# A change to a kernel

A Trainium2 kernel in raw Bass. Each change is traced through the code before it is run; then its result is given, and at the end why.

## The inputs

From the reference program:

~~~python
kernel_name = 'mk_adaln_d1_jaxref_r4_683526'
_drawn_inputs = setup_inputs
def setup_inputs(seed: int=0):
    np.random.seed(seed)
    _w = jnp.asarray
    def _L0_attn_setup():
        import jax, jax.numpy as jnp
        import numpy as np
        import math
        B, T, E = (1, 512, 256)
        H = 16
        D = E // H
        L = 64
        key = jax.random.key(seed)
        ks = jax.random.split(key, 7)
        s = lambda fan: 1.0 / math.sqrt(fan)
        return {'hidden_states': jax.random.normal(ks[0], (B, T, E), dtype=jnp.float32), 'Wq': jax.random.normal(ks[1], (E, E), dtype=jnp.float32) * s(E), 'Wk_down': jax.random.normal(ks[2], (L, E), dtype=jnp.float32) * s(E), 'Wv_down': jax.random.normal(ks[3], (L, E), dtype=jnp.float32) * s(E), 'q_to_latent': jax.random.normal(ks[4], (H, D, L), dtype=jnp.float32) * s(D), 'v_up': jax.random.normal(ks[5], (H, L, D), dtype=jnp.float32) * s(L), 'Wout': jax.random.normal(ks[6], (E, E), dtype=jnp.float32) * s(E)}
    _L0_attn_in = _L0_attn_setup()
    def _L0_ffn_setup():
        import jax, jax.numpy as jnp
        import numpy as np
        import math
        E = 16
        TOP_K = 2
        D = 256
        F = 1024
        SH = 512
        key = jax.random.key(seed)
        ks = jax.random.split(key, 10)
        s = lambda k, shape, fan: jax.random.normal(k, shape, jnp.float32) / np.sqrt(fan)
        return {'x': jax.random.normal(ks[0], (32, 64, D), jnp.float32), 'gate_w': s(ks[1], (E, D), D), 'up_w': s(ks[2], (E, F, D), D), 'up_b': s(ks[3], (E, F), D), 'gw': s(ks[4], (E, F, D), D), 'gb': s(ks[5], (E, F), D), 'down_w': s(ks[6], (E, D, F), F), 'down_b': s(ks[7], (E, D), F), 'sh_gate_w': s(ks[8], (SH, D), D), 'sh_up_w': s(ks[9], (SH, D), D), 'sh_down_w': s(jax.random.fold_in(key, 11), (D, SH), SH)}
    _L0_ffn_in = _L0_ffn_setup()
    _L0_c = _w((lambda *s: np.random.randn(*s).astype(np.float32) * 0.05)(8, 256))
    _L0_wmod = _w((lambda *s: np.random.randn(*s).astype(np.float32) * 0.05)(256, 6 * 256) * 256 ** (-0.5))
    _d = {'L0_attn_hidden_states': _L0_attn_in['hidden_states'], 'L0_attn_Wq': _L0_attn_in['Wq'], 'L0_attn_Wk_down': _L0_attn_in['Wk_down'], 'L0_attn_Wv_down': _L0_attn_in['Wv_down'], 'L0_attn_q_to_latent': _L0_attn_in['q_to_latent'], 'L0_attn_v_up': _L0_attn_in['v_up'], 'L0_attn_Wout': _L0_attn_in['Wout'], 'L0_ffn_gate_w': _L0_ffn_in['gate_w'], 'L0_ffn_up_w': _L0_ffn_in['up_w'], 'L0_ffn_up_b': _L0_ffn_in['up_b'], 'L0_ffn_gw': _L0_ffn_in['gw'], 'L0_ffn_gb': _L0_ffn_in['gb'], 'L0_ffn_down_w': _L0_ffn_in['down_w'], 'L0_ffn_down_b': _L0_ffn_in['down_b'], 'L0_ffn_sh_gate_w': _L0_ffn_in['sh_gate_w'], 'L0_ffn_sh_up_w': _L0_ffn_in['sh_up_w'], 'L0_ffn_sh_down_w': _L0_ffn_in['sh_down_w'], 'L0_c': _L0_c, 'L0_wmod': _L0_wmod}
    _x0 = _d['L0_attn_hidden_states']
    _d['L0_attn_hidden_states'] = jax.random.normal(jax.random.fold_in(jax.random.key(seed), 1), (8, 512, 256), dtype=_x0.dtype)
    del _x0
    return _d
def setup_inputs(seed=0):
    import zlib
    import numpy as np
    out = dict(_drawn_inputs(seed))
    spreads = {}
    factors = {'L0_ffn_up_b': 5.241, 'L0_ffn_gb': 5.091, 'L0_ffn_down_b': 6.25}
    for name, (base, spread) in spreads.items():
        noise = np.random.default_rng([zlib.crc32(name.encode()), seed]).standard_normal(out[name].shape)
        drawn = base * np.exp(spread * noise) if base else spread * noise
        out[name] = jnp.asarray(drawn.astype(out[name].dtype))
    for name, factor in factors.items():
        out[name] = (out[name] * factor).astype(out[name].dtype)
    return out
~~~

## The kernel

This version passes the check below. Parts that the changes do not touch are left out, as marked.

~~~python
from contextlib import ExitStack
import concourse.bass as bass
from concourse import mybir
ALU = mybir.AluOpType
ACT = mybir.ActivationFunctionType
F32 = mybir.dt.float32
F32R = mybir.dt.float32r
BF16 = mybir.dt.bfloat16
I32 = mybir.dt.int32
U32 = mybir.dt.uint32
NB = 8
T = 512
D = 256
NH = 16
DH = 16
NU = 16
NE = 16
F = 1024
SH = 512
CAP = 512
EPS = 1e-5
NEG = -1e30
ROW = D + NE + D
# ... lines 24 to 30 stand in the diff
        "outb": 0, "p0": 0, "p1": 1, "s2": 1, "h0": 1, "h1": 0, "s0": 1, "o0": 0, "o1": 1, "h2": 0, "h3": 1, "s1": 0}
ORDER = []
for _b in range(NB):
    for _m in range(4):
        ORDER.append(("glu", _b, _m))
# ... lines 36 to 45 stand in the diff
        return nc.dram_tensor(name, shape, dt).ap()
    def at(name, addr, shape, dt=F32):
        return nc.alloc_sbuf_tensor_at(name, shape, dt, offset=addr)
    held = ExitStack()
    def sem(name):
        return held.enter_context(nc.semaphore(name))
    def kn(src):
        return src.rearrange("(k p) n -> p k n", p=128)
    LB = held.enter_context(nc.psum_tensor("LB", [128, 1536], F32))
    MB = held.enter_context(nc.psum_tensor("MB", [128, 1536], F32))
    UB = held.enter_context(nc.psum_tensor("UB", [128, 512], F32))
    XB = held.enter_context(nc.psum_tensor("XB", [128, 512], F32))
    SPARE = (XB, UB)
    modD = dram("modD", [NB, 6, D])
    rdD = dram("rdD", [NU, 8, 512])
    hD = dram("hD", [NB, 128, 2, 2, 512])
    xD = dram("xD", [NB, 128, 4, D])
# ... lines 63 to 71 left out
    ubT = at("ubT", 20608, [128, NE, 8])
    gbT = at("gbT", 21120, [128, NE, 8])
# ... lines 74 to 106 left out
    NMh = [at(f"NMh{i}", 186144 + 512 * i, [16, 128], F32R) for i in range(2)]
    NMl = [at(f"NMl{i}", 187168 + 512 * i, [16, 128], F32R) for i in range(2)]
    junk = at("junk", 188192, [128, 1280], BF16)
    Us = [at(f"Us{i}", 190752 + 2048 * i, [128, 512]) for i in range(2)]
    P = [at(f"P{i}", 194848 + 5120 * i, [128, 1280]) for i in range(NP)]
    wor = at("wor", 70784, [128, 512])
    grr = at("grr", 72832, [128, 96])
    modS = at("modS", 73216, [NB, 6 * D])
    modA = at("modA", 79360, [NB, 2, D])
    modB = at("modB", 81408, [NB, 2, D])
    wqr = at("wqr", 194848, [128, 512])
    kdr = at("kdr", 196896, [64, 4, 256])
    WM = at("WM", 200992, [128, 2, 3 * 512])
    kd, vd, q2, vu = (kdr[:, i, :] for i in range(4))
    gr, cT, sT = grr[:, 0:32], grr[:, 32:48], grr[:, 64:80]
    iotab = at("iotab", 21632, [128, 128], BF16)
    S = at("S", 21888, [128, 512])
    jk = at("jk", 23936, [128, 512], BF16)
    EQ = at("EQ", 27008, [128, 512])
    SC = at("SC", 29056, [128, 512])
    GT = at("GT", 63360, [128, 512])
    PT = at("PT", 65408, [128, 512])
    sm = at("sm", 33152, [128, 16])
    si = at("si", 33216, [128, 4], I32)
    VB = at("VB", 67456, [128, 512])
    VR = at("VR", 69504, [128, 8])
    XG = [at(f"XG{i}", 21888 + 8448 * i, [128, 4, ROW]) for i in range(2)]
    WG0 = [at(f"WG0{p}", 38784 + 8192 * i, [128, 2, F], F32R) for i, p in enumerate("hl")]
    WU0 = [at(f"WU0{p}", 55168 + 8192 * i, [128, 2, F], F32R) for i, p in enumerate("hl")]
    OH = at("OH", 71552, [128, 32, 128], BF16)
    V4 = at("V4", 79744, [128, 4, 2, 512], BF16)
    R = at("R", 87936, [128, 512], BF16)
    IDX = [at(f"IDX{i}", 88960 + 32 * i, [128, 4], U32) for i in range(3)]
    sm2 = at("sm2", 89056, [128, 8])
    WG = [WG0, [at(f"WG1{p}", 91136 + 8192 * i, [128, 2, F], F32R) for i, p in enumerate("hl")]]
    WU = [WU0, [at(f"WU1{p}", 107520 + 8192 * i, [128, 2, F], F32R) for i, p in enumerate("hl")]]
    WR = [at("WR0", 123904, [128, 2048]), at("WR1", 140288, [128, 2048])]
    XT = [at("XT0", 132096, [128, 2, 2, 512], F32R), at("XT1", 148480, [128, 2, 2, 512], F32R)]
    WD = [at(f"WD{p}", 156672 + 8192 * i, [128, 8, D], F32R) for i, p in enumerate("hl")]
    SIL = [at(f"SIL{i}", 173056 + 2048 * i, [128, 512]) for i in range(2)]
    HF = [at(f"HF{i}", 177152 + 2048 * i, [128, 512]) for i in range(2)]
    HTh, HTl = at("HTh", 181248, [128, 8, 512], F32R), at("HTl", 197632, [128, 8, 512], F32R)
    EO = at("EO", 214016, [128, 4, D])
    tb = [at(f"tb{i}", 218112 + 1024 * i, [128, D]) for i in range(2)]
    DB = [at(f"DB{i}", 220160 + 1024 * i, [128, D]) for i in range(2)]
    XL = at("XL", 222208, [128, 4, D])
# ... lines 153 to 165 left out
    c_gt, c_tab, c_h2d, c_xd = (sem(n) for n in ("c_gt", "c_tab", "c_h2d", "c_xd"))
# ... lines 167 to 181 left out
    d_hf, d_cut, d_tb, d_eo, d_top, d_oh, d_idx, d_xt = (sem(n) for n in (
        "d_hf", "d_cut", "d_tb", "d_eo", "d_top", "d_oh", "d_idx", "d_xt"))
    (g_ks, g_fill, g_rs1, g_P, g_nf, g_hn, g_x2, g_rs2, g_h2, g_ht) = (sem(n) for n in (
        "g_ks", "g_fill", "g_rs1", "g_P", "g_nf", "g_hn", "g_x2", "g_rs2", "g_h2", "g_ht"))
# ... lines 186 to 209 left out
    def cut_of(p, j):
        kind = (p - 2) % 3 if p > 1 else None
        if p == 0:
            rv = WR[0][:, 1024 * (j // 2):1024 * (j // 2) + 1024].rearrange("p (k n) -> p k n", k=2)
            return (WG[1], WU[1])[j // 2], rv, slice(j % 2, j % 2 + 1), slice(0, SH)
        if p == 1 or kind == 2:
            k = 4 if p == 1 else 8
            return WD, WR[p % 2][:, 0:k * D].rearrange("p (k n) -> p k n", k=k), slice(2 * j, 2 * j + 2), slice(0, D)
        e_ = (p - 2) // 3
        rv = WR[p % 2][:, 0:2 * F].rearrange("p (k n) -> p k n", k=2)
        return (WG, WU)[kind][e_ % 2], rv, slice(j % 2, j % 2 + 1), slice(512 * (j // 2), 512 * (j // 2) + 512)
    def sync_program(e):
# ... lines 222 to 226 left out
        def load_gate_rows(b):
            e.dma_start(tab[b * T:(b + 1) * T, D + NE:ROW], modD[b, 5:6, :].broadcast_to([T, D])).then_inc(c_gt, 16)
        def stack(u, half):
# ... lines 230 to 235 left out
            hs = slice(4 * half, 4 * half + 4)
            for kind, dst in ((0, QS), (1, KS)):
                src = ST[2 * (u % 2) + kind]
                for r, part in enumerate((0, 1, 0) if kind == 0 else (0, 0, 1)):
                    e.dma_start(dst[base + 16 * r:base + 16 * r + 16, hs, :].bitcast(F32),
                                src[64 * half:64 * half + 64, part, :].bitcast(F32)).then_inc(c_stack[2 * (u % 2) + half], 16)
# ... lines 242 to 256 left out
        def store_x2(b):
            e.wait_ge(g_x2, 2 * b + 2)
            e.dma_start(xD[b], X[:, b % 4, :, :]).then_inc(c_xd, 16)
        def store_h2(b):
            e.wait_ge(g_h2, 2 * b + 2)
# ... lines 262 to 286 left out
        for u in range(NU):
            b, odd = u // 2, u % 2
            for k in range(8):
                if not odd:
                    if b >= 2 and k == 2:
                        store_x2(b - 2)
                    if b >= 2 and k == 5 and b + 2 < NB:
                        e.wait_ge(a_th, 2 * b - 2)
                        e.wait_ge(c_xd, 16 * (b - 1))
# ... lines 296 to 300 left out
                    e.wait_ge(d_mod, 1)
                    e.dma_start(modD.rearrange("b r d -> b (r d)"), modS[:]).then_inc(c_mod, 16)
                if (u, k) == (1, 2):
                    e.wait_ge(c_mod, 16)
                    load_bt(0)
                    load_bt(1)
                if k == 5 and u:
                    inverses(u - 1)
                if k == 4 and u + 2 < NU:
                    stack(u + 2, 0)
                if k == 6 and u:
                    spread_inverses(u - 1)
                if k == 5:
                    take_heads(u, 0)
                if k == 1 and u:
                    take_heads(u - 1, 1)
                if odd and b >= 2 and k == 4:
# ... lines 318 to 324 stand in the diff
                    e.dma_start(WR[0][:, 0:1024].rearrange("p (k n) -> p k n", k=2), kn(sg)).then_inc(c_wr[0], 16)
                    e.dma_start(WR[0][:, 1024:2048].rearrange("p (k n) -> p k n", k=2), kn(su)).then_inc(c_wr[0], 16)
                if (u, k) == (NU - 2, 7):
                    e.wait_ge(c_h2d, 16)
                    e.wait_ge(p_pv, 4 * (NB - 2) + 4)
                    e.dma_start(XT[0][:].bitcast(F32), hD[0]).then_inc(c_xt[0], 16)
        def load_xl(b):
            if b:
                e.wait_ge(d_eo, 4 * b)
            e.wait_ge(c_xd, 16 * (b + 1))
            e.dma_start(GBt[:], modD[b, 5:6, :].broadcast_to([128, D])).then_inc(c_gbt, 16)
            e.dma_start(XL[:], xD[b]).then_inc(c_xl, 16)
        def load_h(b):
            if b >= 2:
                e.wait_ge(p_up, n_glu(b - 2, 3))
            e.wait_ge(c_h2d, 16 * (b + 1))
            e.dma_start(XT[b % 2][:].bitcast(F32), hD[b]).then_inc(c_xt[b % 2], 16)
# ... lines 342 to 353 left out
        for w, (kind, b, i) in enumerate(ORDER):
            if w == 0:
                store_x2(NB - 2)
            if w == 3:
                store_h2(NB - 2)
            if w == 4:
                store_x2(NB - 1)
                store_split(NB - 2)
            if w == 6:
                store_h2(NB - 1)
            if w == W_TOPK:
                store_split(NB - 1)
            if kind == "glu" and i == 1 and b + 1 < NB:
                load_h(b + 1)
            if w == 12:
                e.wait_ge(d_top, 2)
                for k in range(4):
                    dst = tab.rearrange("(b k p) r -> k p b r", k=4, p=128)[k, :, :, D:D + NE]
                    e.dma_start(dst, PT[:, k * 128:(k + 1) * 128].rearrange("p (b e) -> p b e", e=NE)).then_inc(c_sco, 16)
            if w in range(14, 30, 2):
                load_gate_rows((w - 14) // 2)
            if w == 8:
                e.wait_ge(g_h2, 2 * NB)
                e.dma_start(VR[:], cpos[:, 512:520]).then_inc(c_pos, 16)
                e.dma_start(VB[:], cpos[:, 1024:1536]).then_inc(c_pos, 16)
            if w == W_LOAD:
                e.wait_ge(d_cut, n_cut(0))
                e.dma_start(WR[0][:].rearrange("p (k n) -> p k n", k=2), kn(gw[0])).then_inc(c_wr[0], 16)
                e.wait_ge(d_cut, n_cut(1))
                e.dma_start(WR[1][:].rearrange("p (k n) -> p k n", k=2), kn(uw[0])).then_inc(c_wr[1], 16)
            if kind == "down" and i == 1:
                store_out(b)
        def load_piece(p, src):
            e.wait_ge(d_cut, n_cut(p - 2))
            k = 8 if p % 3 == 1 else 2
            e.dma_start(WR[p % 2][:].rearrange("p (k n) -> p k n", k=k), kn(src)).then_inc(c_wr[p % 2], 16)
        def load_db(x_):
            if x_ >= 2:
                e.wait_ge(d_eo, n_edown(x_ - 2, 3))
            e.dma_start(DB[x_ % 2][:], db[x_:x_ + 1, :].broadcast_to([128, D])).then_inc(c_db[x_ % 2], 16)
        load_piece(piece_d(0), dw[0])
        load_db(0)
        for x_ in range(NE - 1):
# ... lines 397 to 403 left out
    def tensor_program(e):
# ... lines 405 to 430 left out
        def rows_by_weight(ps, lh, ll, wh, wl, i):
            for j in range(2):
                ts = slice((2 * i + j) * 128, (2 * i + j) * 128 + 128)
# ... lines 434 to 446 left out
        def h2T(b, c, name):
            e.wait_ge(g_h2, 2 * b + 2)
# ... lines 449 to 460 left out
        def maxima(u, k, pair=None):
# ... lines 462 to 464 left out
            for j, i in enumerate((1, 2, 0, 3)):
                if n and j != 2:
                    e.wait_ge(d_mx, 3 * (n - 1) + (1, 2, None, 3)[j])
                elif n == 0 and j == 0:
# ... lines 469 to 483 left out
        def main(u, k):
# ... lines 485 to 492 left out
            for j in (2, 1, 3, 0):
                if n == 0:
                    e.wait_ge(a_rows, 1)
                elif j in (2, 0) and not (last and k == 1):
# ... lines 497 to 508 left out
        def pv(u, g, part):
            b, c = u // 2, u % 2
            if part == 0:
# ... lines 512 to 515 left out
            for j in (2 * part, 2 * part + 1):
# ... lines 517 to 521 left out
            if part:
# ... lines 523 to 607 left out
        def topk_step(t):
            if t == 0:
                e.wait_ge(d_top, 1)
# ... lines 611 to 613 left out
            elif T_BIT <= t < T_SEL - 1:
                e.wait_ge(d_top, t + 1)
                e.matmul(XB[:, 0:1], Gm, cnt, start=True, stop=True).then_inc(p_top, 1)
            elif t == T_SEL:
                e.wait_ge(d_top, t + 1)
                e.matmul(XB[:, 1:2], Gm, cc, start=True, stop=True)
                e.matmul(XB[:, 2:3], Lm, PT[:, 511:512], start=True, stop=True).then_inc(p_top, 1)
            elif t == T_TIE:
                e.wait_ge(d_top, t + 1)
                e.matmul(XB[:, 3:4], Lm, PT[:, 511:512], start=True, stop=True).then_inc(p_top, 1)
            elif t == T_POS:
                e.wait_ge(d_top, t + 1)
# ... lines 626 to 639 left out
        def glu(n, m, wg, wu, xt, hook):
            i = m % 2
            ps = (LB, MB)[i]
            cs = slice(128 * m, 128 * m + 128)
# ... lines 644 to 653 left out
        def down(n, q, slots, g0, fs, piece=None):
            ps = (LB, MB)[q % 2][:, 1024:1280]
            ts = slice(128 * q, 128 * q + 128)
# ... lines 657 to 667 left out
        def index(x_):
            e.wait_ge(d_oh, 4 * x_ + 4)
            if x_:
                e.wait_ge(d_xt, 2 * x_)
            e.wait_ge(d_top, T_VAL + 3 if x_ else T_VAL + 1)
            for k in range(32):
                m = e.matmul(UB[:, 0:8], OH[:, k, :], V4[:].rearrange("p q v j -> p (q v) j")[:, :, k * 16 + x_],
                             start=(k == 0), stop=(k == 31))
            m.then_inc(p_idx, 1)
        def turn(x_, ck):
            if ck == 0:
                e.wait_ge(c_xg[x_ % 2], 64 * (x_ // 2 + 1))
                if x_:
                    e.wait_ge(d_xt, 2 * x_ - 1)
            else:
                e.wait_ge(d_idx, x_ + 1)
                if x_:
                    e.wait_ge(d_xt, 2 * x_)
            for q in range(4):
                m = e.transpose(SPARE[ck][:, q * 128:(q + 1) * 128], XG[x_ % 2][:, q, ck * 128:(ck + 1) * 128], ident)
            m.then_inc(p_turn, 1)
        e.wait_ge(a_p, 2 * 8 * NU)
        e.wait_ge(d_cut, n_cut(0))
        ticks[0] = -1000
        for w, (kind, b, i) in enumerate(ORDER):
            if w == 1:
                scores(NB - 3, "s2")
# ... lines 695 to 700 stand in the diff
                scores(NB - 2, "s1")
            if w == 6:
                h2T(NB - 1, 0, "h0")
                h2T(NB - 1, 1, "h1")
            if w == W_TOPK:
                ticks[0] = -5
            if w == W_INDEX:
                index(0)
            if w in (44, 45):
                turn(0, w - 44)
            if kind == "glu":
                if i == 0:
                    e.wait_ge(c_xt[b % 2], 16 * (b // 2 + 1))
                glu(n_glu(b, i) - 1, i, shG, shU, XT[b % 2], last_scores if w == 6 else tick)
            else:
                if b == 0 and i == 0:
                    e.wait_ge(d_cut, n_cut(1))
                for q in (2 * i, 2 * i + 1):
                    slots = [4 * (b % 2) + j for j in range(4)]
                    down(n_down(b, q) - 1, q, slots, 4 * b, (0, 1))
                    tick()
                    down(n_down(b, q) - 1, q, slots, 4 * b, (2, 3))
                    tick()
        for x_ in range(NE):
            nxt = x_ + 1 < NE
            e.wait_ge(d_xt, 2 * x_ + 2)
            for m_ in range(8):
# ... lines 728 to 734 stand in the diff
            slots, g0, d0 = list(range(8)), n_eglu(x_, 0) - 1, n_edown(x_, 0) - 1
            down(d0, 0, slots, g0, range(7), piece_d(x_))
            down(d0 + 1, 1, slots, g0, range(4))
            down(d0, 0, slots, g0, (7,))
            down(d0 + 1, 1, slots, g0, (4, 5, 6, 7))
            down(d0 + 2, 2, slots, g0, range(8))
            down(d0 + 3, 3, slots, g0, range(8))
    def scalar_program(e):
        def scale1(b, half):
            e.wait_ge(g_rs1, b + 1)
            if b:
                e.wait_ge(p_hT, 2 * b)
            for k in (2 * half, 2 * half + 1):
                m = e.activation(xh[:, k, :], X[:, b % 4, k, :], ACT.Identity, bias=nm1[:, k:k + 1], scale=rs[:, k:k + 1])
            m.then_inc(a_xh, 1)
        def hT(b, c, name):
            e.wait_ge(p_hT, 2 * b + c + 1)
# ... lines 752 to 782 left out
        def store_max(u, half):
# ... lines 784 to 787 left out
            for r, part in enumerate((NMh, NMl)):
                e.dma_start(QS[base + 48 + r:base + 49 + r, 4 * half:4 * half + 4, :].rearrange(
                    "p h (i t) -> p (h i) t", t=128).bitcast(F32), part[half][:].bitcast(F32)).then_inc(c_nm[half], 16)
# ... lines 791 to 810 left out
        def scale2(b, half):
            e.wait_ge(g_rs2, b + 1)
            if b:
                e.wait_ge(g_h2, 2 * b)
# ... lines 815 to 823 left out
        def cut(p, j):
            (wh, _), rv, ks, cs = cut_of(p, j)
            e.wait_ge(c_wr[p % 2], n_piece(p))
            if p == 0:
                e.wait_ge(p_v, 2 * NB)
                e.wait_ge(c_stack[0], 96 * (NU // 2))
                e.wait_ge(c_stack[1], 96 * (NU // 2))
            elif p in (piece_g(0), piece_u(0)):
                e.wait_ge(p_sc, NB)
                e.wait_ge(c_xd, 16 * NB)
            elif p > 1 and p % 3 == 1:
                e.wait_ge(p_down, n_edown((p - 4) // 3, 0) - 1)
            elif p > 1:
                e.wait_ge(p_up, n_eglu((p - 2) // 3 - 2, 7))
            e.activation(wh[:, ks, cs], rv[:, ks, cs], ACT.Copy).then_inc(a_cut, 1)
        late = []
        def flush():
            if late:
                n, slot, i, hfree = late.pop()
# ... lines 843 to 849 left out
        def glu(n, m, bias, slot, hfree):
# ... lines 851 to 856 left out
            late.append((n, slot, i, hfree))
# ... lines 858 to 882 left out
        for u in range(NU):
            b, odd = u // 2, u % 2
            new, new2, old, old2 = b + 1 < NB, b + 2 < NB, 1 <= b, 2 <= b
            for k in range(8):
# ... lines 887 to 902 left out
                    if k in (6, 7) and new:
                        qk(b + 1, 1, k - 6, ("q1", "k1")[k - 6])
                    if k == 2 and old:
                        split_heads(u - 2)
                    if k in (3, 4) and old2:
                        scale2(b - 2, k - 3)
                else:
                    if k == 1 and old2:
                        h2T(b - 2, 0, "h2a")
                    if k in (2, 3) and new:
                        vproj(b + 1, k - 2, f"v{k - 2}")
                    if k == 3 and old2:
                        h2T(b - 2, 1, "h2b")
                    if k == 3 and old:
                        split_heads(u - 2)
                    if k in (2, 4) and new2:
# ... lines 919 to 926 stand in the diff
            if w == 2:
                split_heads(NU - 1)
                scale2(NB - 2, 0)
# ... lines 930 to 939 stand in the diff
                h2T(NB - 1, 0, "h0")
                h2T(NB - 1, 1, "h1")
            if w == W_TOPK:
                e.wait_ge(d_lg, NB)
                e.wait_ge(c_xd, 16 * NB)
                e.activation(S[:], LG[:], ACT.Exp, scale=-1.0).then_inc(a_score, 1)
            if w in (44, 45):
                turn(0, w - 44)
            if kind == "glu":
                glu(n_glu(b, i) - 1, i, 0.0, 4 * (b % 2) + i, n_down(b - 2, 3) if b >= 2 else 0)
            elif b == NB - 1 and i == 0:
                flush()
            if w >= W_PIECES:
                j = w - W_PIECES
                cut(piece_g(0) + j // 4, j % 4)
        cut(piece_u(0), 2)
        cut(piece_u(0), 3)
        for x_ in range(NE):
            nxt = x_ + 1 < NE
            for m_ in range(8):
                glu(n_eglu(x_, m_) - 1, m_, gbT[:, x_, m_:m_ + 1], m_, n_edown(x_, 0) - 1)
                if m_ < 4:
                    cut(piece_d(x_), m_)
                if nxt and m_ >= 4:
                    cut(piece_g(x_ + 1), m_ - 4)
                if nxt and m_ >= 6:
                    turn(x_ + 1, m_ - 6)
            flush()
            if nxt:
                for j in range(4):
                    cut(piece_u(x_ + 1), j)
    def vector_program(e):
# ... lines 972 to 1091 left out
        for u in range(NU):
            b, odd = u // 2, u % 2
            new, new2, old, old2 = b + 1 < NB, b + 2 < NB, 1 <= b, 2 <= b
            for k in range(8):
# ... lines 1096 to 1132 left out
                    if k == 7 and old and new:
                        outproj(b - 1, 0, "outa")
                if (u, k) == (0, 2):
                    gates = modS[:].rearrange("p (a r d) -> p a r d", a=2, r=3)[:, :, 2, :]
                    e.wait_ge(a_rows, 1)
                    kept(e.scalar_tensor_tensor(out=modA[:], in0=gates, scalar=-1.0, in1=gates, op0=ALU.mult, op1=ALU.max))
                    kept(e.tensor_scalar(modB[:], gates, 0.0, 2.0, ALU.is_ge, ALU.mult))
                    settled()
                    e.tensor_scalar(modA[:], modA[:], 0.25, None, ALU.max)
                    kept(e.tensor_scalar(modB[:], modB[:], -1.0, None, ALU.add))
                    settled()
                    e.tensor_tensor(gates, modA[:], modB[:], ALU.mult)
                    e.tensor_scalar(modS[:, 4 * D:5 * D], modS[:, 4 * D:5 * D], 1.0, None, ALU.add).then_inc(d_mod, 1)
                if (u, k) == (0, 4):
                    split_weight("wo", wor[:])
                    grv = gr.rearrange("p (k n) -> p k n", k=2)
                    e.wait_ge(g_fill, 1)
# ... lines 1150 to 1157 stand in the diff
            e.tensor_tensor(xs, xs, tf[:], ALU.add).then_inc(g_x2, 1)
        def normalise(u):
            e.wait_ge(c_us[0], 32 * (u + 1))
            e.wait_ge(c_us[1], 32 * (u + 1))
            e.wait_ge(c_hd[u % 2], 16 * (u // 2 + 1))
            e.wait_ge(g_hn, u)
            e.tensor_tensor(nf[:], HT[u % 2][:], DN[u % 2][:], ALU.mult).then_inc(g_nf, 1)
        def split_heads(u):
            e.wait_ge(a_hn, u + 1)
            e.tensor_tensor(HNl[:, u % 2, :], nf[:], HNh[:, u % 2, :].bitcast(F32), ALU.subtract).then_inc(g_hn, 1)
        def shift2(b, half):
            ks = slice(2 * half, 2 * half + 2)
            e.wait_ge(a_th, 2 * b + half + 1)
            e.wait_ge(p_h2T, 2 * b)
            e.wait_ge(c_tab, 16 * b)
            kept(e.tensor_tensor(th[:, ks, :], th[:, ks, :], BT[b % 2][:, 2:3, :].broadcast_to([128, 2, D]), ALU.mult))
            settled()
            e.tensor_tensor(H2[:, ks, :], th[:, ks, :], BT[b % 2][:, 1:2, :].broadcast_to([128, 2, D]), ALU.add).then_inc(g_h2, 1)
# ... lines 1176 to 1184 left out
        def topk_step(t):
            if t == 0:
# ... lines 1187 to 1191 left out
                e.memset(cur, 1 << 29).then_inc(d_top, 1)
            elif t == 1:
                e.wait_ge(p_top, 1)
                e.tensor_copy(PT[:], UB[:]).then_inc(d_top, 1)
            elif t < T_SEL:
                n = 29 - (t - T_BIT)
                if n < 29:
# ... lines 1199 to 1204 left out
                    else:
                        e.tensor_tensor(cur, cur, drop, ALU.bitwise_xor).then_inc(d_top, 1)
                if n >= 0:
                    settled()
                    if n == 29:
                        e.wait_ge(d_top, 1)
                    e.tensor_scalar(jk[:], S[:], cur.bitcast(F32), None, ALU.is_ge, ALU.add, accum_out=cnt).then_inc(d_top, 1)
            elif t == T_SEL:
                kept(e.memset(SC[:], 0.0))
                e.wait_ge(d_top, T_SEL)
                e.tensor_scalar(GT[:], S[:], thr, None, ALU.is_gt, ALU.add, accum_out=cc)
# ... lines 1216 to 1218 left out
                e.tensor_tensor_scan(PT[:], EQ[:], SC[:], 0.0, ALU.add, ALU.add).then_inc(d_top, 1)
            elif t == T_TIE:
                e.wait_ge(p_top, T_SEL - 1)
# ... lines 1222 to 1224 left out
                kept(e.tensor_scalar(PT[:], PT[:], offe, need, ALU.add, ALU.is_le))
                settled()
                kept(e.tensor_tensor(EQ[:], EQ[:], PT[:], ALU.mult))
                settled()
                kept(e.tensor_tensor(GT[:], GT[:], EQ[:], ALU.add))
                settled()
                e.tensor_tensor_scan(PT[:], GT[:], SC[:], 0.0, ALU.add, ALU.add).then_inc(d_top, 1)
            elif t == T_POS:
                e.wait_ge(p_top, T_SEL)
                kept(e.tensor_copy(offs, XB[:, 3:4]))
                settled()
                e.scalar_tensor_tensor(out=EQ[:], in0=PT[:], scalar=offs, in1=GT[:], op0=ALU.add, op1=ALU.mult).then_inc(d_top, 1)
            elif t == T_VAL:
                e.wait_ge(p_top, T_SEL + 1)
                kept(e.tensor_scalar(PT[:], UB[:], -1.0, None, ALU.add))
                settled()
                e.wait_ge(c_pos, 32)
                e.wait_ge(c_h2d, 16 * NB)
                e.wait_ge(c_tab, 16 * NB)
                rows(slice(0, 1), d_own)
                own[0] += 1
                values(slice(0, 1))
            elif t in (T_HOT, T_HOT + 1):
                if t == T_HOT:
# ... lines 1249 to 1258 stand in the diff
            p_, g_ = of(PT[:], es), of(GT[:], es)
            kept(e.tensor_scalar(g_, p_, 128.0, None, ALU.is_ge))
            for v_ in (256.0, 384.0):
                settled()
                kept(e.scalar_tensor_tensor(out=g_, in0=p_, scalar=v_, in1=g_, op0=ALU.is_ge, op1=ALU.add))
            settled()
            e.scalar_tensor_tensor(out=of(R[:], es), in0=g_, scalar=-128.0, in1=p_, op0=ALU.mult, op1=ALU.add).then_inc(done, 1)
        def values(es):
            for q in range(4):
                e.tensor_scalar(of(V4[:, q, 0, :], es), of(GT[:], es), float(q), VR[:, 0:1], ALU.is_equal, ALU.mult)
                m = e.scalar_tensor_tensor(out=of(V4[:, q, 1, :], es), in0=of(GT[:], es), scalar=float(q), in1=of(VB[:], es),
                                           op0=ALU.is_equal, op1=ALU.mult)
            m.then_inc(d_top, 1)
        def tick():
            ticks[0] += 1
            if ticks[0] > 0 and ticks[0] % 3 == 0:
                topk_step(ticks[0] // 3)
        def onehot(x_, part):
            ks = slice(8 * part, 8 * part + 8)
            rv = R[:].rearrange("p (k e) -> p k e", e=NE)[:, ks, x_:x_ + 1].broadcast_to([128, 8, 128])
            if x_:
                e.wait_ge(p_idx, x_)
            e.tensor_tensor(OH[:, ks, :], rv, iotab[:].unsqueeze(1).broadcast_to([128, 8, 128]), ALU.is_equal).then_inc(d_oh, 1)
        def index(x_):
            e.wait_ge(p_idx, x_ + 1)
            if x_ >= 3:
                e.wait_ge(c_xg[(x_ - 3) % 2], 64 * ((x_ - 3) // 2 + 1))
                e.wait_ge(c_scat, 64 * (x_ - 2))
            kept(e.tensor_copy(sm2[:], UB[:, 0:8]))
            settled()
            sv = sm2[:].rearrange("p (q v) -> p q v", v=2)
            e.scalar_tensor_tensor(out=IDX[x_ % 3][:], in0=sv[:, :, 1], scalar=128.0, in1=sv[:, :, 0], op0=ALU.mult,
                                   op1=ALU.add).then_inc(d_idx, 1)
        def turn(x_, ck):
            e.wait_ge(a_xt, 2 * x_ + ck + 1)
            e.tensor_tensor(XT[x_ % 2][:, 1, ck, :], SPARE[ck][:], XT[x_ % 2][:, 0, ck, :].bitcast(F32), ALU.subtract).then_inc(d_xt, 1)
        def glu(n, m, bias):
            i = m % 2
            e.wait_ge(p_up, n + 1)
            e.wait_ge(a_sil, n + 1)
            if n >= 2:
                e.wait_ge(g_ht, n - 1)
            e.scalar_tensor_tensor(out=HF[i][:], in0=(LB, MB)[i][:, 512:1024], scalar=bias, in1=SIL[i][:], op0=ALU.add,
                                   op1=ALU.mult).then_inc(d_hf, 1)
        for w, (kind, b, i) in enumerate(ORDER):
            if w == 1:
                normalise(NU - 1)
# ... lines 1306 to 1312 stand in the diff
                for j in range(2):
                    outproj(NB - 1, j, f"o{j}")
                    add_x(NB - 1, j)
# ... lines 1316 to 1321 stand in the diff
                shift2(NB - 1, 0)
                shift2(NB - 1, 1)
                scores(NB - 2, "s1")
            if w == 6:
                h2T(NB - 1, 0, "h0")
                h2T(NB - 1, 1, "h1")
                scores(NB - 1, "s0")
            if w == W_TOPK:
                ticks[0] = -5
                topk_step(0)
            if w == W_INDEX:
                index(0)
            if w in (44, 45):
                turn(0, w - 44)
            if kind == "glu":
                for _ in range(4):
                    tick()
                glu(n_glu(b, i) - 1, i, 0.0)
            else:
                for q in (2 * i, 2 * i + 1):
                    tick()
                    tick()
                    n = n_down(b, q)
                    e.wait_ge(p_down, n)
                    e.wait_ge(c_gbt, 16 * (b + 1))
                    e.tensor_tensor(tb[q % 2][:], (LB, MB)[q % 2][:, 1024:1280], GBt[:], ALU.mult).then_inc(d_tb, 1)
                    e.wait_ge(d_tb, n)
                    e.wait_ge(c_xl, 16 * (b + 1))
                    if b:
                        e.wait_ge(c_out, 16 * b)
                    e.tensor_tensor(EO[:, q, :], tb[q % 2][:], XL[:, q, :], ALU.add).then_inc(d_eo, 1)
            if w >= W_PIECES:
                j = w - W_PIECES
# ... lines 1355 to 1374 stand in the diff
                n = n_edown(x_, q)
                e.wait_ge(p_down, n)
                e.wait_ge(c_db[x_ % 2], 16 * (x_ // 2 + 1))
                e.tensor_tensor(tb[q % 2][:], (LB, MB)[q % 2][:, 1024:1280], DB[x_ % 2][:], ALU.add).then_inc(d_tb, 1)
                e.wait_ge(d_tb, n)
                if x_:
                    e.wait_ge(c_scat, 64 * x_)
                else:
                    e.wait_ge(c_out, 16 * NB)
                xg = XG[x_ % 2]
                e.scalar_tensor_tensor(out=EO[:, q, :], in0=tb[q % 2][:], scalar=xg[:, q, D + x_:D + x_ + 1],
                                       in1=xg[:, q, D + NE:ROW], op0=ALU.mult, op1=ALU.mult).then_inc(d_eo, 1)
                if nxt:
                    cut(e, piece_u(x_ + 1), q)
    def cut(e, p, j):
        (wh, wl), rv, ks, cs = cut_of(p, j)
        e.wait_ge(a_cut, n_cut(p, j))
        e.tensor_tensor(wl[:, ks, cs], rv[:, ks, cs], wh[:, ks, cs].bitcast(F32), ALU.subtract).then_inc(d_cut, 1)
    def pool_program(e):
# ... lines 1394 to 1430 left out
        def shift2(b, half):
            ks = slice(2 * half, 2 * half + 2)
            e.wait_ge(a_th, 2 * b + half + 1)
            if b:
                e.wait_ge(p_h2T, 2 * b)
                e.wait_ge(c_tab, 16 * b)
            e.wait_ge(c_bt[b % 2], 16 * (b // 2 + 1))
            kept(e.tensor_tensor(th[:, ks, :], th[:, ks, :], BT[b % 2][:, 2:3, :].broadcast_to([128, 2, D]), ALU.mult))
            settled()
            e.tensor_tensor(H2[:, ks, :], th[:, ks, :], BT[b % 2][:, 1:2, :].broadcast_to([128, 2, D]), ALU.add).then_inc(g_h2, 1)
# ... lines 1441 to 1456 left out
        for u in range(NU):
            b, odd = u // 2, u % 2
            new2, old, old2 = b + 2 < NB, 1 <= b, 2 <= b
            for k in range(8):
                main(u, k)
                if not odd:
# ... lines 1463 to 1472 left out
                    if k in (4, 6) and old2:
                        shift2(b - 2, k // 6)
# ... lines 1475 to 1485 left out
        normalise(NU - 2)
        split_heads(NU - 2)
        moments(NB - 2, d_mv2, rs2, nm2, g_rs2)
        def glu(n, m, slot, hfree):
            i = m % 2
            e.wait_ge(a_ht, n + 1)
            if hfree:
                e.wait_ge(p_down, hfree)
            e.tensor_tensor(HTl[:, slot, :], HF[i][:], HTh[:, slot, :].bitcast(F32), ALU.subtract).then_inc(g_ht, 1)
        def index(x_):
            e.wait_ge(d_idx, x_ + 1)
            if x_ >= 2:
                e.wait_ge(d_eo, n_edown(x_ - 2, 3))
            for q in range(4):
                e.indirect_dma_start(out=XG[x_ % 2][:, q, :], out_offset=None, in_=tab,
                                     in_offset=bass.IndirectOffsetOnAxis(ap=IDX[x_ % 3][:, q:q + 1], axis=0)
# ... lines 1502 to 1507 stand in the diff
            if w == W_INDEX:
                e.wait_ge(c_sco, 64)
                e.wait_ge(c_gt, 16 * NB)
                e.wait_ge(c_tab, 16 * NB)
                index(0)
            n = n_glu(b, i) - 1
            if kind == "glu" and n:
                pb, pm = (n - 1) // 4, (n - 1) % 4
                glu(n - 1, pm, 4 * (pb % 2) + pm, n_down(pb - 2, 3) if pb >= 2 else 0)
            elif kind == "down" and b == NB - 1 and i == 0:
                glu(4 * NB - 1, 3, 4 * (b % 2) + 3, n_down(b - 2, 3))
        e.wait_ge(c_out, 16 * NB)
        for x_ in range(NE):
# ... lines 1521 to 1527 stand in the diff
                e.wait_ge(c_scat, 64 * x_)
            for q in range(4):
                e.wait_ge(d_eo, n_edown(x_, q))
                e.indirect_dma_start(out=out2, out_offset=bass.IndirectOffsetOnAxis(ap=IDX[x_ % 3][:, q:q + 1], axis=0),
                                     in_=EO[:, q, :], in_offset=None, compute_op=ALU.add).then_inc(c_scat, 16)
        e.wait_ge(c_scat, 64 * NE)
    with held, nc.Block() as block:
        block.sync(sync_program)
        block.scalar(scalar_program)
        block.gpsimd(pool_program)
        block.vector(vector_program)
        block.tensor(tensor_program)
def constants():
    import numpy as np
    p = np.arange(128)
    cst = np.zeros((128, 512), np.float32)
# ... lines 1544 to 1553 left out
def kernel(**inputs):
# ... lines 1555 to 1562 left out
    laid = {
# ... lines 1564 to 1572 left out
        "ub": c(g["ffn_up_b"].reshape(NE, 8, 128).transpose(2, 0, 1).reshape(128, NE * 8)),
        "gw": c(g["ffn_gw"].transpose(0, 2, 1)),
        "gb": c(g["ffn_gb"].reshape(NE, 8, 128).transpose(2, 0, 1).reshape(128, NE * 8)),
# ... lines 1576 to 1594 left out
~~~

## The check

Each version is built for the chip and then run in the instruction-level simulator with its race detector on. The run must end, and the outputs must be finite and agree with the reference within bounds. A version can fail by a data race, a semaphore race, a deadlock, NaN or inf, wrong values, a read of memory that it has not written, or a refusal by the build. The simulator fills memory that was never written with NaN and refuses most reads of bytes that still belong to an earlier tile.

## Change 1, to the kernel above

~~~diff
--- before.py
+++ after.py
@@ -24,7 +24,7 @@
 NP = 6
 T_BIT = 2
 T_SEL = T_BIT + 31
-T_TIE, T_POS, T_VAL, T_HOT, T_VAL1, T_VAL2, T_END = (T_SEL + i for i in (1, 2, 3, 4, 6, 7, 8))
+T_TIE, T_POS, T_VAL, T_HOT = (T_SEL + i for i in (1, 2, 3, 4))
 SPAN = {0: (0, 512), 1: (512, 384), 3: (896, 128), 2: (1024, 256)}
 MSPAN = {3: (0, 512), 2: (512, 384), 0: (896, 128), 1: (1024, 256)}
 BANK = {"sc": 0, "q0": 0, "k0": 1, "q1": 1, "k1": 0, "h2a": 0, "v0": 1, "v1": 1, "h2b": 0, "hTa": 0, "hTb": 0, "outa": 1,
@@ -36,10 +36,12 @@
         if _b and _m < 2:
             ORDER.append(("down", _b - 1, _m))
 ORDER += [("down", NB - 1, 0), ("down", NB - 1, 1)]
+W_FIRST = [(NU - 2, 5), (NU - 2, 6), (NU - 2, 7), (NU - 1, 0)]
 W_TOPK = 7
 W_LOAD = 12
 W_PIECES = 42
 W_INDEX = 38
+W_LOOK = [3] + [1] * (NE - 1)
 def block_program(nc, x, wq, wkd, wvd, q2l, vup, wo, gate, uw, ub, gw, gb, dw, db, sg, su, sd, ct, wmod,
                   cst, cpos, out):
     def dram(name, shape, dt=F32):
@@ -318,7 +320,7 @@
                     store_split(b - 2)
                 if k == 7 and u + 2 < NU:
                     stack(u + 2, 1)
-                if (u, k) == (NU - 2, 0):
+                if (u, k) == (NU - 2, 2):
                     e.wait_ge(p_v, 2 * NB)
                     for i in range(4):
                         e.wait_ge(c_stack[i], 96 * (NU // 2))
@@ -695,6 +697,7 @@
             if w == 3:
                 outproj(NB - 1, 0, "o0")
                 outproj(NB - 1, 1, "o1")
+            if w == 4:
                 h2T(NB - 2, 0, "h1")
                 h2T(NB - 2, 1, "h0")
             if w == 5:
@@ -728,7 +731,7 @@
                 if m_ % 4 == 0:
                     e.wait_ge(d_cut, n_cut(piece_u(x_), 1 + m_ // 2))
                 glu(n_eglu(x_, m_) - 1, m_, WG[x_ % 2], WU[x_ % 2], XT[x_ % 2], no_tick)
-                if nxt and m_ == 1:
+                if nxt and m_ == W_LOOK[x_]:
                     index(x_ + 1)
                 if nxt and m_ >= 6:
                     turn(x_ + 1, m_ - 6)
@@ -919,8 +922,8 @@
                         scale1(b + 2, k // 4)
                     if k in (5, 6) and new2:
                         hT(b + 2, k - 5, ("hTa", "hTb")[k - 5])
-                if u == NU - 2 and k >= 4:
-                    cut(0, k - 4)
+                if (u, k) in W_FIRST:
+                    cut(0, W_FIRST.index((u, k)))
         store_heads(NU - 1, 1)
         split_heads(NU - 2)
         for w, (kind, b, i) in enumerate(ORDER):
@@ -930,10 +933,9 @@
                 scale2(NB - 2, 1)
                 cut(1, 0)
                 cut(1, 1)
-            if w == 3:
+            if w == 4:
                 h2T(NB - 2, 0, "h1")
                 h2T(NB - 2, 1, "h0")
-            if w == 4:
                 scale2(NB - 1, 0)
                 scale2(NB - 1, 1)
             if w == 6:
@@ -1150,8 +1152,8 @@
                     kept(e.tensor_copy(GPh[:, :, 112:128], grv))
                     settled()
                     e.tensor_tensor(GPl[:, :, 112:128], grv, GPh[:, :, 112:128].bitcast(F32), ALU.subtract).then_inc(d_gate, 1)
-                if u == NU - 2 and k >= 4:
-                    cut(e, 0, k - 4)
+                if (u, k) in W_FIRST:
+                    cut(e, 0, W_FIRST.index((u, k)))
         def add_x(b, i):
             xs = X[:, b % 4, 2 * i:2 * i + 2, :]
             e.wait_ge(d_tf, 2 * b + i + 1)
@@ -1249,10 +1251,6 @@
                     e.wait_ge(d_top, T_VAL + 1)
                 onehot(0, 2 * (t - T_HOT))
                 onehot(0, 2 * (t - T_HOT) + 1)
-            elif t == T_VAL1:
-                rows(slice(1, NE), d_top)
-            elif t == T_VAL2:
-                values(slice(1, NE))
         def of(tile, es):
             return tile.rearrange("p (k e) -> p k e", e=NE)[:, :, es]
         def rows(es, done):
@@ -1306,7 +1304,6 @@
                 split_heads(NU - 1)
                 scores(NB - 3, "s2")
             if w == 2:
-                shift2(NB - 2, 0)
                 cut(e, 1, 0)
                 cut(e, 1, 1)
             if w == 3:
@@ -1316,6 +1313,7 @@
                 stats2(NB - 1, 0)
                 stats2(NB - 1, 1)
                 moments2(NB - 1)
+            if w == 4:
                 h2T(NB - 2, 0, "h1")
                 h2T(NB - 2, 1, "h0")
             if w == 5:
@@ -1355,20 +1353,25 @@
                 cut(e, piece_g(0) + j // 4, j % 4)
         cut(e, piece_u(0), 2)
         cut(e, piece_u(0), 3)
-        for part in range(4):
-            onehot(1, part)
         for x_ in range(NE):
-            nxt = x_ + 1 < NE
+            nxt, late = x_ + 1 < NE, W_LOOK[x_]
             for m_ in range(8):
                 glu(n_eglu(x_, m_) - 1, m_, ubT[:, x_, m_:m_ + 1])
                 if m_ < 4:
                     cut(e, piece_d(x_), m_)
-                if nxt and m_ == 1:
+                if x_ == 0 and m_ == 0:
+                    rows(slice(1, NE), d_top)
+                if x_ == 0 and m_ in (1, 2):
+                    onehot(1, 2 * m_ - 2)
+                    onehot(1, 2 * m_ - 1)
+                if x_ == 0 and m_ == 1:
+                    values(slice(1, NE))
+                if nxt and m_ == late:
                     index(x_ + 1)
                 if nxt and m_ >= 4:
                     cut(e, piece_g(x_ + 1), m_ - 4)
-                if x_ + 2 < NE and 2 <= m_ < 6:
-                    onehot(x_ + 2, m_ - 2)
+                if x_ + 2 < NE and late < m_ < late + 5:
+                    onehot(x_ + 2, m_ - late - 1)
                 if nxt and m_ >= 6:
                     turn(x_ + 1, m_ - 6)
             for q in range(4):
@@ -1502,6 +1505,7 @@
                                      ).then_inc(c_xg[x_ % 2], 16)
         for w, (kind, b, i) in enumerate(ORDER):
             if w == 2:
+                shift2(NB - 2, 0)
                 shift2(NB - 2, 1)
             if w == 3:
                 moments(NB - 1, d_mv2, rs2, nm2, g_rs2)
@@ -1521,7 +1525,7 @@
             for m_ in range(8):
                 if m_:
                     glu(n_eglu(x_, m_ - 1) - 1, m_ - 1, m_ - 1, n_edown(x_, 0) - 1)
-                if m_ == 1 and x_ + 1 < NE:
+                if m_ == W_LOOK[x_] and x_ + 1 < NE:
                     index(x_ + 1)
             glu(n_eglu(x_, 7) - 1, 7, 7, n_edown(x_, 0) - 1)
             if x_:
~~~

### Trace

1. Hunks in diff order.
- Constants: T_VAL1, T_VAL2 and T_END go; T_VAL = 37 and T_HOT = 38 stay.
- W_FIRST and W_LOOK = [3, 1, 1, ...] are new.
- Sync: the WR[0] load of piece 0 moves from (14, 0) to (14, 2).
- - Tensor: h2T(6) moves from w 3 to w 4; index(x_+1) follows W_LOOK (semaphores d_oh, d_xt, d_top, p_idx; bank UB).
- Scalar: cut(0, j) moves to the W_FIRST places; h2T(6) moves to w 4.
- Vector: cut(0, j) moves likewise; the top-k branches for `rows(slice(1, NE), d_top)` and `values(slice(1, NE))` go; shift2(6, 0) goes; h2T(6) moves to w 4. In the expert loop at x_ = 0, rows runs at m_ 0, onehot(1, ·) at m_ 1 and 2, and values at m_ 1; index and onehot(x_+2) follow `late`. Buffers include PT, GT, R, V4, VB, VR and OH.
- Pool: shift2(6, 0) is added at w 2; index follows W_LOOK.

2. Piece 0 cuts. W_FIRST gives (14,5), (14,6), (14,7), (15,0), so j = 0, 1, 2, 3 on both the scalar and vector queues. Scalar increments a_cut and vector waits `a_cut, n_cut(p, j)`, in the same j order as before. Scalar's own waits in cut (`c_wr`, `p_v`, `c_stack`) travel with the call. The first four cuts precede cut(1, 0) at w 2, so the counts keep their sequence. Could the load at (14,2) come too late for the scalar wait at (14,5)? The sync queue needs `p_v, 2 * NB` and c_stack before it; the lines feeding those at the end of the unit loop are partly left out, and nothing printed shows a cycle.

3. shift2(6, 0) on Pool. Pool's shift2 waits a_th 13, p_h2T 12, c_tab 96 and c_bt, then does `th * BT` followed by `settled()` and the add, which increments g_h2. Vector's copy waited on the first three in the printed lines, so Pool's waits include them. Total increments of g_h2 stay at two per batch, with the two halves now on one queue. Operands are SBUF tiles, which GpSimd may use. Scalar's scale2(7) waits `g_h2, 2 * b` = 14, produced at Pool's w 2 before anything scalar does at w 4 is needed. Its count is met.

4. h2T(6) at w 4. The tensor, vector and scalar programs all move it together, in the order c = 0 then c = 1. At w 4 scalar runs h2T(6) and then scale2(7), and vector's shift2(7) at w 5 follows. Tensor still issues h2T(6) before scores(6, "s1") at w 5. The bodies of h2T are mostly left out; the relative order on each queue is consistent.

5. d_top. Each top-k step increments once, so t = 0 to 37 leaves 38 = T_VAL + 1. rows then makes 39 and values 40 = T_VAL + 3. Tensor's index(x_ ≥ 1) waits T_VAL + 3, so the removed branches are matched by the moved calls. Steps t = 39 and 40 (minus T_HOT + 1 = 39) fall through without an increment in the printed chain.

6. d_oh and p_idx for expert 1. Tensor's index(1) waits d_oh 8: four from onehot(0), four from onehot(1) at m_ 1 and 2. It is issued after glu m_ 3, so vector reaches its fourth onehot first, and vector's index(1) at m_ 3 waits p_idx 2. There is no cycle. For x_ = 0, late = 3, onehot(2, m_ - 4) runs at m_ 4 to 7 with `p_idx, 2`; for x_ = 1, late = 1, parts 0 to 3 run at m_ 2 to 5. Counts 12 and 16 follow.

7. Do the inputs of the moved rows still exist? rows reads PT and reads and writes GT; values reads GT, VB and VR. In bytes per partition: GT is 63360 to 65408, PT 65408 to 67456, VB 67456 to 69504, VR 69504 to 69536. WU0's second half, "WU0l", starts at 55168 + 8192 = 63360 and is [128, 2, 1024] of four bytes: 63360 to 71552. It covers all four. Row k = 0 is exactly GT in columns 0:512 and PT in columns 512:1024; row k = 1 starts with VB, then VR.

8. When is WU0l written? `cut(e, piece_u(0), j)` has kind 1 and e_ = 0, so `(WG, WU)[kind][e_ % 2]` is WU[0], and vector writes `wl[:, ks, cs]`. ORDER has 32 glu and 16 down entries, so w ends at 47. W_PIECES = 42: w 42 to 45 cut piece_g(0), w 46 and 47 cut piece_u(0) j 0 and 1. The lines `cut(e, piece_u(0), 2)` and `cut(e, piece_u(0), 3)` precede the expert loop. By j: 0 writes GT's bytes, 2 writes PT's, 1 writes VB's, 3 writes VR's.

9. When did the old calls run? ticks is -5 at w 7 with four ticks per entry. T_VAL2 was 40, so tick 120, or 125 ticks in: about w 38, before w 46. In the new version rows runs at x_ = 0, m_ = 0, after every one of these cuts. PT there holds low parts of the up weight. `g_ = is_ge(PT, 128.0)` then writes GT, so indices for experts 1 to 15 are built from weights, and the low part for expert 0 is overwritten.

10. Is that overwrite ordered against the tensor engine? Vector's m_ 0 does `glu` (waits p_up for the first pair), cut(piece_d, 0), then rows. Tensor's glu at m_ 1 takes `WU[x_ % 2]`, both halves, columns 128:256, inside GT's 512 columns. `of(GT, es)` with e = 1 to 15 covers all columns but every sixteenth. The p_up wait orders only m_ 0's reads before the write. The printed tensor loop has no wait between m_ 0 and m_ 1, and d_top is awaited only in index, after m_ 3. The wait lines inside tensor's glu are left out; bank reuse of MB by m_ 1 concerns earlier products, since rows follows vector's m_ 0 product and m_ 1's is later. As the Trainium architecture page puts it, engines run in parallel unless a semaphore lies between them. So the weight reads for m_ 1 meet unordered writes by VectorE.

11. R in the same place: rows writes R with a d_top increment, and onehot(1, 0) at m_ 1 reads R after `p_idx, 1`, with only a glu and a cut between. No printed vector wait on d_top 39 lies there. The Vector engine page warns that the pipeline drain does not make a same-engine read-after-write safe, though one intervening op removed the measured case. This is a secondary suspicion.

12. Weighing. The overlay of GT, PT, VB and VR by WU0l is certain on every schedule. Its data are finite weights, so left to run it would give wrong token indices and a spoiled expert 0. The write into GT against tensor's reads of WU0l in expert 0 comes at the same moment, has no ordering in the printed lines, and the detector is on, so it should be reported before outputs are compared. The forecast is a data race, with wrong values as the next most likely report.

Verdict before the run: it fails with a data race (chance of passing: 3 in 100).

### Result

The version read memory that it had not written, or went out of bounds.

~~~text
RuntimeError: Attempt to read data for sbuf tensor PT_132 (id: 89) accessed memory that's potentially conflicting with
  - WU0l_142 (line 50, 
~~~

## Trying a fix

Steps 7 to 9 found this: the refused read is that of "PT_132", by `rows(slice(1, NE), d_top)` at x_ = 0, m_ = 0, and "WU0l_142" is the overlaying weight tile. The message is cut after "line 50". Both `rows` and `values` must precede w 46.

~~~diff
--- before.py
+++ after.py
@@ -1351,4 +1351,7 @@
             if w >= W_PIECES:
                 j = w - W_PIECES
+                if j == 0:
+                    rows(slice(1, NE), d_top)
+                    values(slice(1, NE))
                 cut(e, piece_g(0) + j // 4, j % 4)
         cut(e, piece_u(0), 2)
@@ -1360,11 +1363,7 @@
                 if m_ < 4:
                     cut(e, piece_d(x_), m_)
-                if x_ == 0 and m_ == 0:
-                    rows(slice(1, NE), d_top)
                 if x_ == 0 and m_ in (1, 2):
                     onehot(1, 2 * m_ - 2)
                     onehot(1, 2 * m_ - 1)
-                if x_ == 0 and m_ == 1:
-                    values(slice(1, NE))
                 if nxt and m_ == late:
                     index(x_ + 1)
~~~

At w 42 the last top-k step is done and no cut has touched `WU0l`, so PT, GT, VB and VR are intact. `d_top` still gains two, reaching T_VAL + 3 before tensor's second `index`. R, V4 and OH lie outside the overlay, so the moved `onehot` calls keep their inputs. The remaining risk is a fault in the later `index` and `onehot` order that the refused read hid; the printed counts match, so a pass is likely. Chance of passing: 88 in 100.

The patched version passed the check.

The pass confirms that the refused read is gone. The patch cures the fault: `rows` and `values` finish with PT, GT, VB and VR before the w 46 cut, the first of the cuts that write there. It gives up their place inside expert 0, yet keeps them out of the top-k steps. The patched version was not run on a chip. "must precede w 46" is stricter than needed: a place in w 46 ahead of its cut would do, given a wait or an explicit drain between `values` and that cut, and either bound holds only while those tiles keep their present addresses.

## Why change 1 failed

The check's rule decides: most reads of bytes that still belong to another tile are refused, and here PT's bytes belong to `WU0l`. Before the change, top-k steps 39 and 40 made these calls at w 37 and w 38 on the vector queue, ahead of that queue's `piece_u(0)` cuts.

A chip would be harmed too: by the code, the row indices of experts 1 to 15 would come from weight residues.

The trace in hindsight. Steps 7 to 9 hold and decide the case. Step 12 erred in ranking: it puts the race first and does not name the refused read. Step 9 itself quotes `is_ge(PT, 128.0)`; that instruction reads PT as well as writing GT, and in the run the refused read came first. "left to run it would give wrong token indices" is true of the code, but the simulator does not let it run so far.

Step 1's "T_VAL = 37 and T_HOT = 38" is wrong: T_SEL = 33 gives T_VAL = 36 and T_HOT = 37. In step 5, t = 0 to 36 makes 37 increments of d_top, `rows` makes 38 and `values` 39 = T_VAL + 3; T_HOT + 1 is 38. Step 11's d_top value is 38.

The run stopped before it could show step 10's race, which rests in part on the left-out waits of tensor's `glu`. In the patched version `rows` writes GT before the cuts fill WU0l, so that conflict is gone. Step 11's read of R now comes after the vector queue's `e.wait_ge(d_tb, n)` at w 43, whose count is raised behind `rows` on the same queue.

To carry over. When a call moves later, compare the byte ranges of everything it reads or writes with the tiles written in between; where it reads overwritten bytes, count that refused read as a likely report beside any race made by its write.
